# A change to a kernel

A Trainium2 kernel in raw Bass. Each change is traced through the code before it is run; then its result is given, and at the end why.

## The inputs

From the reference program:

~~~python
kernel_name = 'mk_adj_preln_d2_adj_r2_2f3a7f'
~~~

The reference program's inputs, by name, type and shape:

~~~text
x: float32 [4096, 128]
adj: float32 [4096, 4096]
L0_gnn_weight: float32 [128, 128]
L0_gnn_bias: float32 [128]
L1_gnn_weight: float32 [256, 128]
L1_gnn_bias: float32 [128]
~~~

## The kernel

This version passes the check below. Parts that the changes do not touch are left out, as marked.

~~~python
from contextlib import ExitStack
import numpy as np
import concourse.bass as bass
from concourse import mybir
F32 = mybir.dt.float32
F32R = mybir.dt.float32r
I32 = mybir.dt.int32
ACT = mybir.ActivationFunctionType
ALU = mybir.AluOpType
AX_X = mybir.AxisListType.X
P = 128
N = 4096
D = 128
TILES = N // P
BLOCK = 1024
BLOCKS = N // BLOCK
BT = BLOCK // P
PAIRS = TILES // 2
BANK = 512
HALVES = BLOCK // BANK
UNIT = 2 * BLOCK
SLOTS = 8
HI_BUFS, LO_BUFS = 4, 4
LAYER_UNITS = BLOCKS * PAIRS
LN_EPS = 1e-5
MIN_NORM = 1e-15
BALL = float(np.float32(1.0 - 1e-5))
ATANH_CLIP = float(np.float32(1.0 - 1e-7))
ATANH_BALL = float(0.5 * (np.log1p(np.float64(np.float32(BALL))) - np.log1p(-np.float64(np.float32(BALL)))))
SERIES_BELOW = 0.3
SERIES = [1.0 / (2 * k + 1) for k in range(1, 8)]
KEPT_ORDER = [8, 9, 10, 11, 0, 1, 2, 3, 4, 5, 6, 7, 12, 13, 14, 15]
PLAIN_ORDER = list(range(PAIRS))
KEPT_LOADS = list(range(0, 8))
W0T, W0, W1_SELF, W1_AGG, EYE, CENTER, CONSTS = range(7)
def two_layers(nc, x, x_t, adj_units, consts, bias0, bias1, out):
    with ExitStack() as ctx:
        def sb(name, shape, dt=F32):
            return ctx.enter_context(nc.sbuf_tensor(name, shape, dt))
        def sem(name):
            return ctx.enter_context(nc.semaphore(name))
        ring = sb("ring", [P, SLOTS, UNIT])
        adj_hi = sb("adj_hi", [P, HI_BUFS, UNIT], F32R)
        adj_lo = sb("adj_lo", [P, LO_BUFS, UNIT], F32R)
        x_rows = sb("x_rows", [P, TILES, D])
        h_rows = sb("h_rows", [P, TILES, D])
        feat_hi = sb("feat_hi", [P, TILES, D], F32R)
        feat_lo = sb("feat_lo", [P, TILES, D], F32R)
        tmp_a = sb("tmp_a", [P, BT, D])
        tmp_b = sb("tmp_b", [P, BT, D])
        tmp_c = sb("tmp_c", [P, BT, D])
        cst = sb("cst", [P, CONSTS, D])
        b0_col = sb("b0_col", [P, 1])
        b0_row = sb("b0_row", [P, D])
        b1_row = sb("b1_row", [P, D])
        ones = sb("ones", [P, P])
        b0_sq = sb("b0_sq", [P, 1])
        v_col = sb("v_col", [P, 1])
        bs = sb("bs", [P, 8])
        bn6 = sb("bn6", [P, TILES, 6])
        mv = sb("mv", [P, TILES, 2])
        S = 40
        sc = sb("sc", [P, S, TILES])
        root_tmp = sb("root_tmp", [P, 3, TILES])
        ps_ = sb("ps_", [P, 16, BT])
        half_b = sb("half_b", [P, 2, BT])
        mhalf_b = sb("mhalf_b", [P, BT])
        psum = ctx.enter_context(nc.psum_tensor("psum", [P, 8, BANK], F32))
        turned = psum[:, 4:6, :].rearrange("p a b -> p (a b)")
        prod = psum[:, 6:8, :].rearrange("p a b -> p (a b)")
        const_loaded = sem("const_loaded")
        xt_loaded = [sem(f"xt_loaded{c}") for c in range(BLOCKS)]
        x_loaded = sem("x_loaded")
        slot_loaded = [sem(f"slot_loaded{s}") for s in range(SLOTS)]
        made = sem("made")
        setup_v = sem("setup_v")
# ... lines 77 to 80 left out
        relued = sem("relued")
        squared = sem("squared")
        projected = sem("projected")
        kept = sem("kept")
        reduced = sem("reduced")
        row_v = sem("row_v")
        row_a = sem("row_a")
        tangent = sem("tangent")
        feat_hi_ready = sem("feat_hi_ready")
        feat_lo_ready = sem("feat_lo_ready")
        hi_ready = sem("hi_ready")
        lo_ready = sem("lo_ready")
        unit_done = sem("unit_done")
# ... lines 94 to 101 left out
        stored = sem("stored")
        ident = cst[:, EYE, :]
        def ring_pair(slot):
            return ring[:, slot, :]
        xt_sb = ring[:, 6:8, :].rearrange("p a b -> p (a b)")
        ut = [ring[:, 5, i * BLOCK:(i + 1) * BLOCK] for i in range(2)]
        ut_sq = [ring[:, 4, i * BLOCK:(i + 1) * BLOCK] for i in range(2)]
        mx_sq = [tmp_a, tmp_b]
        cen = psum[:, 0:2, :].rearrange("p a b -> p (a b)")
        u_norm2 = psum[:, 2, 0:TILES]
        mx_dot_b = psum[:, 3, 0:TILES]
        setup_ps = psum[:, 0, 0:2]
        block = ctx.enter_context(nc.Block())
        @block.sync
        def _(sp):
            sp.dma_start(cst[:, :, :], consts).then_inc(const_loaded, 16)
            sp.dma_start(b0_col[:, :], bias0.rearrange("(d a) -> d a", a=1)).then_inc(const_loaded, 16)
            sp.dma_start(b0_row[:, :], bias0.rearrange("(a d) -> a d", a=1).broadcast_to([P, D])).then_inc(const_loaded, 16)
            sp.dma_start(b1_row[:, :], bias1.rearrange("(a d) -> a d", a=1).broadcast_to([P, D])).then_inc(const_loaded, 16)
            for c in range(BLOCKS):
                sp.dma_start(xt_sb[:, c * BLOCK:(c + 1) * BLOCK], x_t[:, c * BLOCK:(c + 1) * BLOCK]).then_inc(xt_loaded[c], 16)
            sp.dma_start(x_rows[:, :, :], x.rearrange("(t p) d -> p t d", p=P)).then_inc(x_loaded, 16)
            def load(slot, unit):
                sp.dma_start(ring_pair(slot), adj_units[unit]).then_inc(slot_loaded[slot], 16)
            for u in range(4):
                load(u, u)
            sp.wait_ge(projected, BLOCKS)
            for u in range(4, SLOTS):
                load(u, u)
            for u in range(SLOTS, PAIRS):
                sp.wait_ge(lo_ready, u - SLOTS + 1)
                load(u % SLOTS, u)
            with sp.Fori(1, BLOCKS) as b:
                for u in range(PAIRS):
                    sp.wait_ge(lo_ready, b * PAIRS + (u - SLOTS + 1))
                    load(u % SLOTS, b * PAIRS + u)
            for k in KEPT_LOADS:
                sp.wait_ge(lo_ready, LAYER_UNITS + k % 4 + 1 + 4 * (k // 4))
                load(k % 4, (BLOCKS - 1) * PAIRS + k)
            with sp.Fori(1, BLOCKS) as b:
                for u in range(PAIRS):
                    sp.wait_ge(lo_ready, b * PAIRS + (LAYER_UNITS + u - SLOTS + 1))
                    load(u % SLOTS, b * (-PAIRS) + ((BLOCKS - 1) * PAIRS + u))
        @block.gpsimd
        def _(pool):
            nc.gpsimd.memset(ones[:, :], 1.0).then_inc(made, 1)
            nc.gpsimd.memset(half_b[:, :, :], 0.5).then_inc(made, 1)
            nc.gpsimd.memset(mhalf_b[:, :], -0.5).then_inc(made, 1)
            pool.wait_ge(made, 3)
            pool.wait_ge(setup_v, 3)
            nc.gpsimd.tensor_tensor(bs[:, 1:2], bs[:, 0:1], half_b[:, 0, 0:1], ALU.pow).then_inc(setup_g, 1)
            with pool.Fori(1, BLOCKS + 1) as b:
                pool.wait_ge(post_v, (b - 1) * POST_V + POSTV["sums"])
                nc.gpsimd.tensor_tensor(ps_[:, 2:4, :], ps_[:, 0:2, :], half_b[:, :, :], ALU.pow).then_inc(post_g, 1)
                pool.wait_ge(post_v, (b - 1) * POST_V + POSTV["var"])
                nc.gpsimd.tensor_tensor(ps_[:, 12, :], ps_[:, 11, :], mhalf_b[:, :], ALU.pow).then_inc(post_g, 1)
        @block.tensor
        def _(pe):
            pe.wait_ge(const_loaded, 64)
            pe.wait_ge(made, 3)
            pe.wait_ge(setup_v, 1)
            nc.tensor.matmul(setup_ps[:, 0:1], cst[:, W0, :], b0_col[:, :], start=True, stop=True)
            nc.tensor.matmul(setup_ps[:, 1:2], ones[:, :], b0_sq[:, :], start=True, stop=True).then_inc(setup_p, 1)
            pe.wait_ge(setup_v, 3)
            def center(c):
                pe.wait_ge(xt_loaded[c], 16)
                if c:
                    pe.wait_ge(relued, c)
                for h in range(HALVES):
                    q = slice(h * BANK, (h + 1) * BANK)
                    mm = nc.tensor.matmul(cen[:, q], cst[:, CENTER, :], xt_sb[:, c * BLOCK + h * BANK:c * BLOCK + (h + 1) * BANK],
                                          start=True, stop=True)
                mm.then_inc(centered, 1)
            def project(c):
                mx = turned if c % 2 == 0 else prod
                pe.wait_ge(relued, c + 1)
                if c >= 2:
                    pe.wait_ge(kept, 2 * (c - 1))
                for t in range(BT):
                    ut_t = ut[c % 2][:, t * P:(t + 1) * P]
                    nc.tensor.matmul(mx[:, t * D:(t + 1) * D], ut_t, cst[:, W0T, :], start=True, stop=True)
                    n = c * BT + t
                    nc.tensor.matmul(mx_dot_b[:, n:n + 1], ut_t, v_col[:, :], start=True, stop=True)
                pe.wait_ge(squared, c + 1)
                for t in range(BT):
                    n = c * BT + t
                    mm = nc.tensor.matmul(u_norm2[:, n:n + 1], ut_sq[c % 2][:, t * P:(t + 1) * P], ones[:, 0:1], start=True, stop=True)
                mm.then_inc(projected, 1)
            center(0)
            for c in range(BLOCKS):
                if c + 1 < BLOCKS:
                    center(c + 1)
                project(c)
            def multiply(n0, b, order, feat_waits, hooks):
                acc0 = (b % 2) * HALVES
                for u, k in enumerate(order):
                    if u in hooks:
                        hooks[u]()
                    if k in feat_waits:
                        pe.wait_ge(feat_hi_ready, feat_waits[k])
                        pe.wait_ge(feat_lo_ready, feat_waits[k])
                    hb, lb = u % HI_BUFS, u % LO_BUFS
                    for part, ready, buf in (("hi", hi_ready, adj_hi[:, hb, :]), ("lo", lo_ready, adj_lo[:, lb, :])):
                        pe.wait_ge(ready, n0 + u + 1)
                        for e in range(2):
                            for w in ((feat_hi, feat_lo) if part == "hi" else (feat_hi,)):
                                for h in range(HALVES):
                                    mm = nc.tensor.matmul(psum[:, acc0 + h, :], w[:, 2 * k + e, :],
                                                          buf[:, e * BLOCK + h * BANK:e * BLOCK + (h + 1) * BANK],
                                                          start=(u == 0 and part == "hi" and e == 0 and w is feat_hi),
                                                          stop=(u == PAIRS - 1 and part == "lo" and e == 1))
                    mm.then_inc(unit_done, 1)
            def turn(src, waits):
                for s, v in waits:
                    pe.wait_ge(s, v)
                for t in range(BT):
                    mm = nc.tensor.transpose(turned[:, t * P:(t + 1) * P], src[:, t, :], ident)
                mm.then_inc(turn_done, 1)
            pe.wait_ge(kept, 2 * BLOCKS)
            pe.wait_ge(row_v, ROW["sums"])
            multiply(0, 0, PLAIN_ORDER, {0: 1, 4: 2, 8: 3, 12: 4}, {})
            with pe.Fori(1, BLOCKS) as b:
                multiply(b * PAIRS, b, PLAIN_ORDER, {}, {
                    1: lambda: turn(tmp_a, [(acc_read, b)])})
            multiply(LAYER_UNITS, 0, KEPT_ORDER, {8: BLOCKS + 1, 0: BLOCKS + 2, 4: BLOCKS + 3, 12: BLOCKS + 4}, {
                1: lambda: turn(tmp_a, [(acc_read, BLOCKS)])})
            def last_products(n):
                pe.wait_ge(last_a, 2 * n)
                for t in range(BT):
                    nc.tensor.matmul(prod[:, t * D:(t + 1) * D], tmp_b[:, t, :], cst[:, W1_SELF, :], start=True, stop=False)
                    mm = nc.tensor.matmul(prod[:, t * D:(t + 1) * D], tmp_a[:, t, :], cst[:, W1_AGG, :], start=False, stop=True)
                mm.then_inc(last_p, 1)
            with pe.Fori(1, BLOCKS) as b:
                multiply(b * PAIRS + LAYER_UNITS, b, PLAIN_ORDER, {}, {
                    1: lambda: turn(tmp_c, [(last_v, (b - 1) * LAST_V + LASTV["h"])]),
                    3: lambda: last_products(b)})
            turn(tmp_c, [(last_v, (BLOCKS - 1) * LAST_V + LASTV["h"])])
            last_products(BLOCKS)
        @block.scalar
        def _(act):
            act.wait_ge(setup_v, 4)
            nc.scalar.activation(bs[:, 3:4], bs[:, 2:3], ACT.Tanh).then_inc(setup_a, 1)
            for c in range(BLOCKS + 1):
                if c < BLOCKS:
                    act.wait_ge(centered, c + 1)
                    if c >= 2:
                        act.wait_ge(projected, c - 1)
                    nc.scalar.activation(ut[c % 2], cen, ACT.Relu).then_inc(relued, 1)
                    act.wait_ge(relued, c + 1)
                    nc.scalar.activation(ut_sq[c % 2], ut[c % 2], ACT.Square).then_inc(squared, 1)
                if c:
                    k = c - 1
                    mx = turned if k % 2 == 0 else prod
                    act.wait_ge(projected, k + 1)
                    nc.scalar.activation(h_rows[:, k * BT:(k + 1) * BT, :].rearrange("p t d -> p (t d)"), mx, ACT.Copy).then_inc(kept, 1)
                    if k >= 2:
                        act.wait_ge(reduced, k - 1)
                    nc.scalar.activation(mx_sq[k % 2][:, :, :].rearrange("p t d -> p (t d)"), mx, ACT.Square).then_inc(kept, 1)
            act.wait_ge(row_v, ROW["ln1_in"])
            nc.scalar.activation(sc[:, 9, :], sc[:, 8, :], ACT.Ln).then_inc(row_a, 1)
            act.wait_ge(row_v, ROW["tanh_in"])
            nc.scalar.activation(sc[:, 11, :], sc[:, 10, :], ACT.Tanh).then_inc(row_a, 1)
            act.wait_ge(row_v, ROW["ln2_in"])
            nc.scalar.activation(sc[:, 13, :], sc[:, 12, :], ACT.Ln).then_inc(row_a, 1)
            def split_hi(n, u, slot, loads, first=False):
                if loads is not None:
                    act.wait_ge(slot_loaded[slot], loads * 16)
                if not first:
                    act.wait_ge(unit_done, n - HI_BUFS + 1)
                nc.scalar.activation(adj_hi[:, u % HI_BUFS, :], ring_pair(slot), ACT.Copy).then_inc(hi_ready, 1)
            def copy_acc(count_before, dst, b):
                act.wait_ge(unit_done, count_before)
                acc = psum[:, ((b - 1) % 2) * HALVES:((b - 1) % 2) * HALVES + HALVES, :] if isinstance(b, int) else \
                    psum[:, bass.ds(((b + 1) % 2) * HALVES, HALVES), :]
                return nc.scalar.activation(dst[:, :, :].rearrange("p t d -> p (t d)"), acc.rearrange("p a b -> p (a b)"), ACT.Copy)
            for u, k in enumerate(PLAIN_ORDER):
                if u % 4 == 0:
                    c = u // 4
                    rows = slice(c * BT, (c + 1) * BT)
                    act.wait_ge(tangent, c + 1)
                    nc.scalar.activation(feat_hi[:, rows, :], h_rows[:, rows, :], ACT.Copy).then_inc(feat_hi_ready, 1)
                split_hi(u, u, u % SLOTS, u // SLOTS + 1, first=u < HI_BUFS)
            nc.scalar.activation(bs[:, 7:8], bs[:, 2:3], ACT.Tanh).then_inc(setup_a, 1)
            def post(b, step):
                base = (b - 1) * POST_A
                if step == 0:
                    i = copy_acc(b * PAIRS, tmp_a, b)
                    i.then_inc(acc_read, 1)
                elif step == 1:
                    act.wait_ge(turn_done, b)
                    nc.scalar.activation(tmp_b[:, :, :].rearrange("p t d -> p (t d)"), turned, ACT.Square).then_inc(post_a, 1)
                elif step == 2:
                    nc.scalar.activation(tmp_c[:, :, :].rearrange("p t d -> p (t d)"), turned, ACT.Relu).then_inc(post_a, 1)
                elif step == 3:
                    act.wait_ge(post_a, base + 2)
                    nc.scalar.activation(tmp_a[:, :, :].rearrange("p t d -> p (t d)"),
                                         tmp_c[:, :, :].rearrange("p t d -> p (t d)"), ACT.Square).then_inc(post_a, 1)
                elif step == 4:
                    act.wait_ge(post_v, (b - 1) * POST_V + POSTV["tanh_in"])
                    nc.scalar.activation(ps_[:, 8, :], ps_[:, 7, :], ACT.Tanh).then_inc(post_a, 1)
            POST_AT = {3: [0], 5: [1], 6: [2, 3], 11: [4]}
            with act.Fori(1, BLOCKS) as b:
                for u in range(PAIRS):
                    for step in POST_AT.get(u, []):
                        post(b, step)
                    split_hi(b * PAIRS + u, u, u % SLOTS, b * 2 + (u // SLOTS + 1))
            def feat_split(c, count):
                rows = slice(c * BT, (c + 1) * BT)
                nc.scalar.activation(feat_hi[:, rows, :], h_rows[:, rows, :], ACT.Relu).then_inc(feat_hi_ready, 1)
            PRE = 2 * BLOCKS
            for u, k in enumerate(KEPT_ORDER):
                n = LAYER_UNITS + u
                if u == 0:
                    act.wait_ge(unit_done, LAYER_UNITS - 4)
                    act.wait_ge(post_v, (BLOCKS - 2) * POST_V + POSTV["h"])
                    feat_split(2, 1)
                if u == 1:
# ... lines 319 to 326 left out
                if u == 13:
                    act.wait_ge(post_v, (BLOCKS - 1) * POST_V + POSTV["h"])
                    feat_split(3, 4)
            def last(b, step):
                if step == 0:
                    copy_acc(b * PAIRS + LAYER_UNITS, tmp_a, b).then_inc(last_a, 1)
                elif step == 1:
                    act.wait_ge(turn_done, b + BLOCKS)
                    nc.scalar.activation(tmp_b[:, :, :].rearrange("p t d -> p (t d)"), turned, ACT.Copy).then_inc(last_a, 1)
                else:
                    act.wait_ge(last_v, (b - 1) * LAST_V + LASTV["y"])
                    act.dma_start(out_blocks[b * -1 + BLOCKS], tmp_c[:, :, :]).then_inc(stored, 16)
            out_blocks = out.rearrange("(g t p) d -> g p t d", p=P, t=BT)
            LAST_AT = {3: 0, 5: 1, 11: 2}
# ... lines 341 to 347 left out
            for step in range(3):
                last(BLOCKS, step)
            act.wait_ge(stored, 16 * BLOCKS)
        @block.vector
        def _(dve):
            V = nc.vector
            def steps(s, names):
                state = {"n": 0}
                def done(ins, name=None):
                    ins.then_inc(s, 1)
                    state["n"] += 1
                    if name:
                        assert names[name] == state["n"], (name, state["n"])
                    return state["n"]
                return done
            dve.wait_ge(const_loaded, 64)
            V.tensor_tensor(b0_sq[:, :], b0_col[:, :], b0_col[:, :], ALU.mult).then_inc(setup_v, 1)
            dve.wait_ge(setup_p, 1)
            V.tensor_copy(v_col[:, :], setup_ps[:, 0:1]).then_inc(setup_v, 1)
            V.tensor_copy(bs[:, 0:1], setup_ps[:, 1:2]).then_inc(setup_v, 1)
            dve.wait_ge(setup_g, 1)
            V.tensor_scalar(bs[:, 2:3], bs[:, 1:2], MIN_NORM, None, ALU.max).then_inc(setup_v, 1)
            dve.wait_ge(setup_a, 1)
            V.tensor_scalar(bs[:, 4:5], bs[:, 3:4], BALL, None, ALU.min).then_inc(setup_v, 1)
            dve.wait_ge(setup_v, 5)
            V.reciprocal(bs[:, 5:6], bs[:, 2:3]).then_inc(setup_v, 1)
            V.tensor_tensor(bs[:, 6:7], bs[:, 4:5], bs[:, 4:5], ALU.mult).then_inc(setup_v, 1)
            dve.wait_ge(setup_v, 6)
            V.tensor_tensor(bs[:, 0:1], bs[:, 4:5], bs[:, 5:6], ALU.mult).then_inc(setup_v, 1)
            cb, y2 = bs[:, 0:1], bs[:, 6:7]
            dve.wait_ge(setup_v, 8)
            done = steps(row_v, ROW)
            dve.wait_ge(x_loaded, 16)
            for t in range(TILES):
                i = V.bn_stats(bn6[:, t, :], x_rows[:, t, :])
            done(i, "bn")
            dve.wait_ge(row_v, ROW["bn"])
            for t in range(TILES):
                i = V.bn_aggr(mv[:, t, :], bn6[:, t, :])
            done(i, "aggr")
            for c in range(BLOCKS):
                dve.wait_ge(kept, 2 * (c + 1))
                V.tensor_reduce(sc[:, 2, c * BT:(c + 1) * BT], mx_sq[c % 2][:, :, :], AX_X, ALU.add).then_inc(reduced, 1)
            dve.wait_ge(row_v, ROW["aggr"])
            V.tensor_scalar(sc[:, 0, :], mv[:, :, 1], LN_EPS, None, ALU.add)
            dve.wait_ge(projected, BLOCKS)
            V.tensor_copy(sc[:, 1, :], u_norm2)
            MB = sc[:, 14, :]
            dve.wait_ge(reduced, BLOCKS)
            done(V.tensor_copy(MB, mx_dot_b), "sums")
            def r(i):
                return sc[:, i, :]
            def need(n):
                dve.wait_ge(row_v, n)
            def artanh(w, ratio, t, ln_name, ln_out, ln_count):
                done(V.tensor_scalar(r(t), r(w), -1.0, 1.0, ALU.mult, ALU.add))
                n = done(V.tensor_tensor(r(t + 3), r(w), r(w), ALU.mult))
                need(n)
# ... lines 406 to 441 left out
            RSTD, UN, MN_ = r(3), r(4), r(5)
# ... lines 443 to 454 left out
            done(V.tensor_tensor(r(10), r(22), r(27), ALU.mult), "tanh_in")
# ... lines 456 to 461 left out
            PN = r(30)
# ... lines 463 to 492 left out
            done(V.tensor_scalar(r(6), r(21), 0.0, None, ALU.max), "zn2")
# ... lines 494 to 499 left out
            n = done(V.reciprocal(r(20), r(39)))
            artanh(19, 12, 23, "ln2_in", 13, 3)
            n = done(V.tensor_tensor(r(21), r(27), r(20), ALU.mult))
            need(n)
            done(V.tensor_tensor(r(22), r(21), r(33), ALU.mult))
            n = done(V.tensor_tensor(r(35), r(21), r(34), ALU.mult))
            need(n)
            done(V.tensor_tensor(r(36), r(22), r(32), ALU.mult))
            n = done(V.tensor_scalar(r(37), r(35), cb, None, ALU.mult))
            need(n)
            def split_lo(n, u, slot, first=False):
                dve.wait_ge(hi_ready, n + 1)
                if not first:
                    dve.wait_ge(unit_done, n - LO_BUFS + 1)
                V.tensor_tensor(adj_lo[:, u % LO_BUFS, :], ring_pair(slot), adj_hi[:, u % HI_BUFS, :].bitcast(F32),
                                ALU.subtract).then_inc(lo_ready, 1)
            bias_part = [tmp_a, tmp_b]
            def tangent_of(c):
                rows = slice(c * BT, (c + 1) * BT)
                V.tensor_tensor(bias_part[c % 2][:, :, :], b0_row[:, None, :].broadcast_to([P, BT, D]),
                                r(37)[:, rows, None].broadcast_to([P, BT, D]), ALU.mult).then_inc(row_v, 1)
                need(ROW_END + c + 1)
                for t in range(BT):
                    j = c * BT + t
                    i = V.scalar_tensor_tensor(out=h_rows[:, j, :], in0=h_rows[:, j, :], scalar=sc[:, 36, j:j + 1],
                                               in1=bias_part[c % 2][:, t, :], op0=ALU.mult, op1=ALU.add)
                i.then_inc(tangent, 1)
            def tangent_lo(c):
                rows = slice(c * BT, (c + 1) * BT)
                dve.wait_ge(feat_hi_ready, c + 1)
                V.tensor_tensor(feat_lo[:, rows, :], h_rows[:, rows, :], feat_hi[:, rows, :].bitcast(F32),
                                ALU.subtract).then_inc(feat_lo_ready, 1)
            ROW_END = n
            assert ROW_END == ROW["end"], ROW_END
            tangent_of(0)
            tangent_lo(0)
            for u in range(PAIRS):
                split_lo(u, u, u % SLOTS, first=u < LO_BUFS)
                if u % 4 == 0 and u // 4 + 1 < BLOCKS:
                    tangent_of(u // 4 + 1)
                if u % 4 == 3 and u // 4 + 1 < BLOCKS:
                    tangent_lo(u // 4 + 1)
            def post(b, step):
                v0, a0, g0 = (b - 1) * POST_V, (b - 1) * POST_A, (b - 1) * 2
                t0 = (b - 1) * BT
                q = lambda i: ps_[:, i, :]
                def did(ins, name):
                    ins.then_inc(post_v, 1)
                if step == 0:
                    dve.wait_ge(post_a, a0 + 1)
                    did(V.tensor_reduce(q(0), tmp_b[:, :, :], AX_X, ALU.add), "s2")
                elif step == 1:
                    dve.wait_ge(post_a, a0 + 3)
                    did(V.tensor_reduce(q(1), tmp_a[:, :, :], AX_X, ALU.add), "sums")
                elif step == 2:
                    dve.wait_ge(post_g, g0 + 1)
                    did(V.tensor_scalar(q(4), q(2), MIN_NORM, None, ALU.max), "un")
                    did(V.tensor_scalar(q(5), q(2), ATANH_BALL, None, ALU.min), "clipped")
                    dve.wait_ge(post_v, v0 + 4)
                    did(V.reciprocal(q(6), q(4)), "run")
                    dve.wait_ge(post_v, v0 + 5)
                    did(V.tensor_tensor(q(9), q(5), q(6), ALU.mult), "c1")
                    dve.wait_ge(post_v, v0 + 6)
                    did(V.tensor_tensor(q(10), q(9), q(3), ALU.mult), "rn0")
                    dve.wait_ge(post_v, v0 + 7)
                    did(V.tensor_scalar(q(7), q(10), MIN_NORM, None, ALU.max), "tanh_in")
                elif step == 3:
                    dve.wait_ge(post_v, v0 + 8)
                    did(V.reciprocal(q(13), q(7)), "rrn")
                    dve.wait_ge(post_v, v0 + 9)
                    did(V.tensor_tensor(q(14), q(13), q(9), ALU.mult), "c2")
                    dve.wait_ge(post_v, v0 + 10)
                    dve.wait_ge(post_a, a0 + 4)
                    did(V.scalar_tensor_tensor(out=q(15), in0=q(8), scalar=BALL, in1=q(14), op0=ALU.min, op1=ALU.mult), "c")
                    dve.wait_ge(post_v, v0 + 11)
                    for t in range(BT):
                        i = V.scalar_tensor_tensor(out=x_rows[:, t0 + t, :], in0=tmp_c[:, t, :], scalar=ps_[:, 15, t:t + 1],
                                                   in1=x_rows[:, t0 + t, :], op0=ALU.mult, op1=ALU.add)
                    did(i, "x1")
                elif step == 4:
                    for t in range(BT):
                        i = V.bn_stats(bn6[:, t, :], x_rows[:, t0 + t, :])
                    did(i, "bn")
                elif step == 5:
                    for t in range(BT):
                        i = V.bn_aggr(mv[:, t, :], bn6[:, t, :])
                    did(i, "aggr")
                    dve.wait_ge(post_v, v0 + 14)
                    did(V.tensor_scalar(q(11), mv[:, 0:BT, 1], LN_EPS, None, ALU.add), "var")
                elif step == 6:
                    dve.wait_ge(post_g, g0 + 2)
                    for t in range(BT):
                        i = V.tensor_scalar(h_rows[:, t0 + t, :], x_rows[:, t0 + t, :], mv[:, t, 0:1], ps_[:, 12, t:t + 1],
                                            ALU.subtract, ALU.mult)
                    did(i, "h")
            def before_post(b, step):
                if step in (4, 5):
                    dve.wait_ge(post_v, (b - 1) * POST_V + {4: 12, 5: 13}[step])
            POST_AT = {5: 0, 6: 1, 8: 2, 11: 3, 12: 4, 13: 5, 15: 6}
            with dve.Fori(1, BLOCKS) as b:
                for u in range(PAIRS):
                    before_post(b, POST_AT.get(u))
                    split_lo(b * PAIRS + u, u, u % SLOTS)
                    if u in POST_AT:
                        post(b, POST_AT[u])
            def feat_split(c, count):
                rows = slice(c * BT, (c + 1) * BT)
                dve.wait_ge(feat_hi_ready, BLOCKS + count)
                V.scalar_tensor_tensor(out=feat_lo[:, rows, :].rearrange("p t d -> p (t d)"),
                                       in0=h_rows[:, rows, :].rearrange("p t d -> p (t d)"), scalar=0.0,
                                       in1=feat_hi[:, rows, :].bitcast(F32).rearrange("p t d -> p (t d)"),
                                       op0=ALU.max, op1=ALU.subtract).then_inc(feat_lo_ready, 1)
            for u, k in enumerate(KEPT_ORDER):
                if u == 0:
                    feat_split(2, 1)
# ... lines 615 to 625 left out
            def last(b, step):
                v0 = (b - 1) * LAST_V
                rows = bass.ds(b * -BT + TILES, BT) if not isinstance(b, int) else slice(TILES - b * BT, TILES - b * BT + BT)
                if step == 0:
                    V.tensor_scalar(tmp_c[:, :, :], h_rows[:, rows, :], 0.0, None, ALU.max).then_inc(last_v, 1)
                else:
                    dve.wait_ge(last_p, b)
                    V.tensor_tensor(tmp_c[:, :, :], prod.rearrange("p (t d) -> p t d", d=D),
                                    b1_row[:, None, :].broadcast_to([P, BT, D]), ALU.add).then_inc(last_v, 1)
                    dve.wait_ge(last_v, v0 + 2)
                    V.scalar_tensor_tensor(out=tmp_c[:, :, :].rearrange("p t d -> p (t d)"),
                                           in0=tmp_c[:, :, :].rearrange("p t d -> p (t d)"), scalar=0.0,
                                           in1=x_rows[:, rows, :].rearrange("p t d -> p (t d)"),
                                           op0=ALU.max, op1=ALU.add).then_inc(last_v, 1)
            with dve.Fori(1, BLOCKS) as b:
                for u in range(PAIRS):
                    split_lo(b * PAIRS + (LAYER_UNITS + u), u, u % SLOTS)
                    if u == 0:
                        last(b, 0)
                    if u == 8:
                        last(b, 1)
                dve.wait_ge(stored, b * 16)
            last(BLOCKS, 0)
            last(BLOCKS, 1)
ROW = {"bn": 1, "aggr": 2, "sums": 3, "roots": 15, "ln1_in": 27, "tanh_in": 40, "zn2": 64, "zn": 76, "ln2_in": 83, "end": 100}
POSTV = {"sums": 2, "tanh_in": 8, "var": 15, "h": 16}
POST_V, POST_A = 16, 4
LASTV = {"h": 1, "y": 3}
LAST_V = 3
KEPT_POST_AT = {5: 0, 6: 1, 8: 2, 9: 3, 10: 4, 11: 5, 12: 6}
def kernel(x, adj, L0_gnn_weight, L0_gnn_bias, L1_gnn_weight, L1_gnn_bias):
    import concourse.bacc as bacc
    from concourse.bass_utils import run_bass_kernel_spmd
    x, adj, w0, w1 = (np.ascontiguousarray(a) for a in (x, adj, L0_gnn_weight, L1_gnn_weight))
    units = adj.reshape(BLOCKS, BLOCK, PAIRS, 2, P).transpose(0, 2, 4, 3, 1)
    units = np.ascontiguousarray(units).reshape(LAYER_UNITS, P, UNIT)
    eye = np.eye(D, dtype=np.float32)
    center = eye - np.float32(1.0 / D)
    consts = np.ascontiguousarray(np.stack([w0.T, w0, w1[:D], w1[D:], eye, center], axis=1))
    arrays = {
        "x": x, "x_t": np.ascontiguousarray(x.T), "adj_units": units, "consts": consts,
        "bias0": np.ascontiguousarray(L0_gnn_bias), "bias1": np.ascontiguousarray(L1_gnn_bias),
    }
    nc = bacc.Bacc("TRN2", target_bir_lowering=False, num_devices=1, dynamic_dma_scratch_size=1024)
    args = [nc.dram_tensor(k, a.shape, mybir.dt.from_np(a.dtype), kind="ExternalInput").ap() for k, a in arrays.items()]
    args.append(nc.dram_tensor("out", (N, D), F32, kind="ExternalOutput").ap())
    two_layers(nc, *args)
    got = run_bass_kernel_spmd(nc, [arrays], core_ids=[0])
    return got.results[0]["out"]
~~~

## The check

Each version is built for the chip and then run in the instruction-level simulator with its race detector on. The run must end, and the outputs must be finite and agree with the reference within bounds. A version can fail by a data race, a semaphore race, a deadlock, NaN or inf, wrong values, a read of memory that it has not written, or a refusal by the build. The simulator fills memory that was never written with NaN and refuses most reads of bytes that still belong to an earlier tile.

## Change 1, to the kernel above

~~~diff
--- before.py
+++ after.py
@@ -27,8 +27,8 @@
 BALL = float(np.float32(1.0 - 1e-5))
 ATANH_CLIP = float(np.float32(1.0 - 1e-7))
 ATANH_BALL = float(0.5 * (np.log1p(np.float64(np.float32(BALL))) - np.log1p(-np.float64(np.float32(BALL)))))
-SERIES_BELOW = 0.3
-SERIES = [1.0 / (2 * k + 1) for k in range(1, 8)]
+SERIES_BELOW = 0.2
+SERIES = [1.0 / (2 * k + 1) for k in range(1, 6)]
 KEPT_ORDER = [8, 9, 10, 11, 0, 1, 2, 3, 4, 5, 6, 7, 12, 13, 14, 15]
 PLAIN_ORDER = list(range(PAIRS))
 KEPT_LOADS = list(range(0, 8))
@@ -55,12 +55,13 @@
         b1_row = sb("b1_row", [P, D])
         ones = sb("ones", [P, P])
         b0_sq = sb("b0_sq", [P, 1])
-        v_col = sb("v_col", [P, 1])
+        w0t_v = sb("w0t_v", [P, D + 1])
         bs = sb("bs", [P, 8])
         bn6 = sb("bn6", [P, TILES, 6])
         mv = sb("mv", [P, TILES, 2])
         S = 40
         sc = sb("sc", [P, S, TILES])
+        row_sums = sb("row_sums", [P, TILES, 2])
         root_tmp = sb("root_tmp", [P, 3, TILES])
         ps_ = sb("ps_", [P, 16, BT])
         half_b = sb("half_b", [P, 2, BT])
@@ -107,9 +108,9 @@
         ut = [ring[:, 5, i * BLOCK:(i + 1) * BLOCK] for i in range(2)]
         ut_sq = [ring[:, 4, i * BLOCK:(i + 1) * BLOCK] for i in range(2)]
         mx_sq = [tmp_a, tmp_b]
-        cen = psum[:, 0:2, :].rearrange("p a b -> p (a b)")
-        u_norm2 = psum[:, 2, 0:TILES]
-        mx_dot_b = psum[:, 3, 0:TILES]
+        cen = [psum[:, 2 * i:2 * i + 2, :].rearrange("p a b -> p (a b)") for i in range(2)]
+        mx_all = psum[:, 4:8, :].rearrange("p a (i c) -> p (a i) c", c=2 * D)
+        mx = mx_all[:, :, 0:D]
         setup_ps = psum[:, 0, 0:2]
         block = ctx.enter_context(nc.Block())
         @block.sync
@@ -165,27 +166,24 @@
             pe.wait_ge(setup_v, 3)
             def center(c):
                 pe.wait_ge(xt_loaded[c], 16)
-                if c:
-                    pe.wait_ge(relued, c)
+                if c >= 2:
+                    pe.wait_ge(relued, c - 1)
                 for h in range(HALVES):
                     q = slice(h * BANK, (h + 1) * BANK)
-                    mm = nc.tensor.matmul(cen[:, q], cst[:, CENTER, :], xt_sb[:, c * BLOCK + h * BANK:c * BLOCK + (h + 1) * BANK],
+                    mm = nc.tensor.matmul(cen[c % 2][:, q], cst[:, CENTER, :], xt_sb[:, c * BLOCK + h * BANK:c * BLOCK + (h + 1) * BANK],
                                           start=True, stop=True)
                 mm.then_inc(centered, 1)
             def project(c):
-                mx = turned if c % 2 == 0 else prod
                 pe.wait_ge(relued, c + 1)
-                if c >= 2:
-                    pe.wait_ge(kept, 2 * (c - 1))
+                if c == 0:
+                    pe.wait_ge(setup_v, 3)
+                else:
+                    pe.wait_ge(kept, 3 * c)
                 for t in range(BT):
-                    ut_t = ut[c % 2][:, t * P:(t + 1) * P]
-                    nc.tensor.matmul(mx[:, t * D:(t + 1) * D], ut_t, cst[:, W0T, :], start=True, stop=True)
-                    n = c * BT + t
-                    nc.tensor.matmul(mx_dot_b[:, n:n + 1], ut_t, v_col[:, :], start=True, stop=True)
+                    nc.tensor.matmul(mx_all[:, t, 0:D + 1], ut[c % 2][:, t * P:(t + 1) * P], w0t_v[:, :], start=True, stop=True)
                 pe.wait_ge(squared, c + 1)
                 for t in range(BT):
-                    n = c * BT + t
-                    mm = nc.tensor.matmul(u_norm2[:, n:n + 1], ut_sq[c % 2][:, t * P:(t + 1) * P], ones[:, 0:1], start=True, stop=True)
+                    mm = nc.tensor.matmul(mx_all[:, t, D + 1:D + 2], ut_sq[c % 2][:, t * P:(t + 1) * P], ones[:, 0:1], start=True, stop=True)
                 mm.then_inc(projected, 1)
             center(0)
             for c in range(BLOCKS):
@@ -217,13 +215,12 @@
                 for t in range(BT):
                     mm = nc.tensor.transpose(turned[:, t * P:(t + 1) * P], src[:, t, :], ident)
                 mm.then_inc(turn_done, 1)
-            pe.wait_ge(kept, 2 * BLOCKS)
-            pe.wait_ge(row_v, ROW["sums"])
-            multiply(0, 0, PLAIN_ORDER, {0: 1, 4: 2, 8: 3, 12: 4}, {})
+            pe.wait_ge(kept, 3 * BLOCKS)
+            multiply(0, 0, PLAIN_ORDER, {g // 2: i + 1 for i, g in enumerate(GROUPS[:-1])}, {})
             with pe.Fori(1, BLOCKS) as b:
                 multiply(b * PAIRS, b, PLAIN_ORDER, {}, {
                     1: lambda: turn(tmp_a, [(acc_read, b)])})
-            multiply(LAYER_UNITS, 0, KEPT_ORDER, {8: BLOCKS + 1, 0: BLOCKS + 2, 4: BLOCKS + 3, 12: BLOCKS + 4}, {
+            multiply(LAYER_UNITS, 0, KEPT_ORDER, {8: NG + 1, 0: NG + 2, 4: NG + 3, 12: NG + 4}, {
                 1: lambda: turn(tmp_a, [(acc_read, BLOCKS)])})
             def last_products(n):
                 pe.wait_ge(last_a, 2 * n)
@@ -239,6 +236,12 @@
             last_products(BLOCKS)
         @block.scalar
         def _(act):
+            def split_hi(n, u, slot, loads, first=False):
+                if loads is not None:
+                    act.wait_ge(slot_loaded[slot], loads * 16)
+                if not first:
+                    act.wait_ge(unit_done, n - HI_BUFS + 1)
+                nc.scalar.activation(adj_hi[:, u % HI_BUFS, :], ring_pair(slot), ACT.Copy).then_inc(hi_ready, 1)
             act.wait_ge(setup_v, 4)
             nc.scalar.activation(bs[:, 3:4], bs[:, 2:3], ACT.Tanh).then_inc(setup_a, 1)
             for c in range(BLOCKS + 1):
@@ -246,41 +249,38 @@
                     act.wait_ge(centered, c + 1)
                     if c >= 2:
                         act.wait_ge(projected, c - 1)
-                    nc.scalar.activation(ut[c % 2], cen, ACT.Relu).then_inc(relued, 1)
+                    nc.scalar.activation(ut[c % 2], cen[c % 2], ACT.Relu).then_inc(relued, 1)
                     act.wait_ge(relued, c + 1)
                     nc.scalar.activation(ut_sq[c % 2], ut[c % 2], ACT.Square).then_inc(squared, 1)
                 if c:
                     k = c - 1
-                    mx = turned if k % 2 == 0 else prod
                     act.wait_ge(projected, k + 1)
-                    nc.scalar.activation(h_rows[:, k * BT:(k + 1) * BT, :].rearrange("p t d -> p (t d)"), mx, ACT.Copy).then_inc(kept, 1)
+                    nc.scalar.activation(h_rows[:, k * BT:(k + 1) * BT, :], mx, ACT.Copy).then_inc(kept, 1)
                     if k >= 2:
                         act.wait_ge(reduced, k - 1)
-                    nc.scalar.activation(mx_sq[k % 2][:, :, :].rearrange("p t d -> p (t d)"), mx, ACT.Square).then_inc(kept, 1)
+                    nc.scalar.activation(mx_sq[k % 2][:, :, :], mx, ACT.Square).then_inc(kept, 1)
+                    nc.scalar.activation(row_sums[:, k * BT:(k + 1) * BT, :], mx_all[:, :, D:D + 2], ACT.Copy).then_inc(kept, 1)
+            for u in range(HI_BUFS):
+                split_hi(u, u, u, 1, first=True)
             act.wait_ge(row_v, ROW["ln1_in"])
             nc.scalar.activation(sc[:, 9, :], sc[:, 8, :], ACT.Ln).then_inc(row_a, 1)
             act.wait_ge(row_v, ROW["tanh_in"])
             nc.scalar.activation(sc[:, 11, :], sc[:, 10, :], ACT.Tanh).then_inc(row_a, 1)
             act.wait_ge(row_v, ROW["ln2_in"])
             nc.scalar.activation(sc[:, 13, :], sc[:, 12, :], ACT.Ln).then_inc(row_a, 1)
-            def split_hi(n, u, slot, loads, first=False):
-                if loads is not None:
-                    act.wait_ge(slot_loaded[slot], loads * 16)
-                if not first:
-                    act.wait_ge(unit_done, n - HI_BUFS + 1)
-                nc.scalar.activation(adj_hi[:, u % HI_BUFS, :], ring_pair(slot), ACT.Copy).then_inc(hi_ready, 1)
             def copy_acc(count_before, dst, b):
                 act.wait_ge(unit_done, count_before)
                 acc = psum[:, ((b - 1) % 2) * HALVES:((b - 1) % 2) * HALVES + HALVES, :] if isinstance(b, int) else \
                     psum[:, bass.ds(((b + 1) % 2) * HALVES, HALVES), :]
                 return nc.scalar.activation(dst[:, :, :].rearrange("p t d -> p (t d)"), acc.rearrange("p a b -> p (a b)"), ACT.Copy)
-            for u, k in enumerate(PLAIN_ORDER):
-                if u % 4 == 0:
-                    c = u // 4
-                    rows = slice(c * BT, (c + 1) * BT)
-                    act.wait_ge(tangent, c + 1)
-                    nc.scalar.activation(feat_hi[:, rows, :], h_rows[:, rows, :], ACT.Copy).then_inc(feat_hi_ready, 1)
-                split_hi(u, u, u % SLOTS, u // SLOTS + 1, first=u < HI_BUFS)
+            for u in range(HI_BUFS, PAIRS + HI_BUFS):
+                if u - HI_BUFS in GROUP_AT:
+                    for g in GROUP_AT[u - HI_BUFS]:
+                        rows = slice(GROUPS[g], GROUPS[g + 1])
+                        act.wait_ge(tangent, g + 1)
+                        nc.scalar.activation(feat_hi[:, rows, :], h_rows[:, rows, :], ACT.Copy).then_inc(feat_hi_ready, 1)
+                if u < PAIRS:
+                    split_hi(u, u, u % SLOTS, u // SLOTS + 1)
             nc.scalar.activation(bs[:, 7:8], bs[:, 2:3], ACT.Tanh).then_inc(setup_a, 1)
             def post(b, step):
                 base = (b - 1) * POST_A
@@ -360,10 +360,17 @@
                         assert names[name] == state["n"], (name, state["n"])
                     return state["n"]
                 return done
+            def split_lo(n, u, slot, first=False):
+                dve.wait_ge(hi_ready, n + 1)
+                if not first:
+                    dve.wait_ge(unit_done, n - LO_BUFS + 1)
+                V.tensor_tensor(adj_lo[:, u % LO_BUFS, :], ring_pair(slot), adj_hi[:, u % HI_BUFS, :].bitcast(F32),
+                                ALU.subtract).then_inc(lo_ready, 1)
             dve.wait_ge(const_loaded, 64)
             V.tensor_tensor(b0_sq[:, :], b0_col[:, :], b0_col[:, :], ALU.mult).then_inc(setup_v, 1)
             dve.wait_ge(setup_p, 1)
-            V.tensor_copy(v_col[:, :], setup_ps[:, 0:1]).then_inc(setup_v, 1)
+            V.tensor_copy(w0t_v[:, D:D + 1], setup_ps[:, 0:1])
+            V.tensor_copy(w0t_v[:, 0:D], cst[:, W0T, :]).then_inc(setup_v, 1)
             V.tensor_copy(bs[:, 0:1], setup_ps[:, 1:2]).then_inc(setup_v, 1)
             dve.wait_ge(setup_g, 1)
             V.tensor_scalar(bs[:, 2:3], bs[:, 1:2], MIN_NORM, None, ALU.max).then_inc(setup_v, 1)
@@ -377,24 +384,27 @@
             cb, y2 = bs[:, 0:1], bs[:, 6:7]
             dve.wait_ge(setup_v, 8)
             done = steps(row_v, ROW)
-            dve.wait_ge(x_loaded, 16)
-            for t in range(TILES):
-                i = V.bn_stats(bn6[:, t, :], x_rows[:, t, :])
-            done(i, "bn")
-            dve.wait_ge(row_v, ROW["bn"])
-            for t in range(TILES):
-                i = V.bn_aggr(mv[:, t, :], bn6[:, t, :])
+            MB = row_sums[:, :, 0]
+            for c in range(BLOCKS):
+                batch = slice(c * BT, (c + 1) * BT)
+                if c == 0:
+                    dve.wait_ge(x_loaded, 16)
+                for t in range(c * BT, (c + 1) * BT):
+                    i = V.bn_stats(bn6[:, t, :], x_rows[:, t, :])
+                done(i, f"bn{c}")
+                dve.wait_ge(kept, 3 * c + 2)
+                V.tensor_reduce(sc[:, 2, batch], mx_sq[c % 2][:, :, :], AX_X, ALU.add).then_inc(reduced, 1)
+                dve.wait_ge(row_v, ROW[f"bn{c}"])
+                for t in range(c * BT, (c + 1) * BT):
+                    i = V.bn_aggr(mv[:, t, :], bn6[:, t, :])
             done(i, "aggr")
-            for c in range(BLOCKS):
-                dve.wait_ge(kept, 2 * (c + 1))
-                V.tensor_reduce(sc[:, 2, c * BT:(c + 1) * BT], mx_sq[c % 2][:, :, :], AX_X, ALU.add).then_inc(reduced, 1)
+            for u in range(LO_BUFS):
+                split_lo(u, u, u, first=True)
             dve.wait_ge(row_v, ROW["aggr"])
-            V.tensor_scalar(sc[:, 0, :], mv[:, :, 1], LN_EPS, None, ALU.add)
-            dve.wait_ge(projected, BLOCKS)
-            V.tensor_copy(sc[:, 1, :], u_norm2)
-            MB = sc[:, 14, :]
             dve.wait_ge(reduced, BLOCKS)
-            done(V.tensor_copy(MB, mx_dot_b), "sums")
+            dve.wait_ge(kept, 3 * BLOCKS)
+            V.tensor_copy(sc[:, 1, :], row_sums[:, :, 1])
+            done(V.tensor_scalar(sc[:, 0, :], mv[:, :, 1], LN_EPS, None, ALU.add), "sums")
             def r(i):
                 return sc[:, i, :]
             def need(n):
@@ -507,38 +517,38 @@
             done(V.tensor_tensor(r(36), r(22), r(32), ALU.mult))
             n = done(V.tensor_scalar(r(37), r(35), cb, None, ALU.mult))
             need(n)
-            def split_lo(n, u, slot, first=False):
-                dve.wait_ge(hi_ready, n + 1)
-                if not first:
-                    dve.wait_ge(unit_done, n - LO_BUFS + 1)
-                V.tensor_tensor(adj_lo[:, u % LO_BUFS, :], ring_pair(slot), adj_hi[:, u % HI_BUFS, :].bitcast(F32),
-                                ALU.subtract).then_inc(lo_ready, 1)
             bias_part = [tmp_a, tmp_b]
-            def tangent_of(c):
-                rows = slice(c * BT, (c + 1) * BT)
-                V.tensor_tensor(bias_part[c % 2][:, :, :], b0_row[:, None, :].broadcast_to([P, BT, D]),
-                                r(37)[:, rows, None].broadcast_to([P, BT, D]), ALU.mult).then_inc(row_v, 1)
-                need(ROW_END + c + 1)
-                for t in range(BT):
-                    j = c * BT + t
+            def tangent_of(g):
+                rows, n = slice(GROUPS[g], GROUPS[g + 1]), GROUPS[g + 1] - GROUPS[g]
+                V.tensor_tensor(bias_part[g % 2][:, 0:n, :], b0_row[:, None, :].broadcast_to([P, n, D]),
+                                r(37)[:, rows, None].broadcast_to([P, n, D]), ALU.mult).then_inc(row_v, 1)
+                need(ROW_END + g + 1)
+                for t in range(n):
+                    j = GROUPS[g] + t
                     i = V.scalar_tensor_tensor(out=h_rows[:, j, :], in0=h_rows[:, j, :], scalar=sc[:, 36, j:j + 1],
-                                               in1=bias_part[c % 2][:, t, :], op0=ALU.mult, op1=ALU.add)
+                                               in1=bias_part[g % 2][:, t, :], op0=ALU.mult, op1=ALU.add)
                 i.then_inc(tangent, 1)
-            def tangent_lo(c):
-                rows = slice(c * BT, (c + 1) * BT)
-                dve.wait_ge(feat_hi_ready, c + 1)
+            def tangent_lo(g):
+                rows = slice(GROUPS[g], GROUPS[g + 1])
+                dve.wait_ge(feat_hi_ready, g + 1)
                 V.tensor_tensor(feat_lo[:, rows, :], h_rows[:, rows, :], feat_hi[:, rows, :].bitcast(F32),
                                 ALU.subtract).then_inc(feat_lo_ready, 1)
             ROW_END = n
             assert ROW_END == ROW["end"], ROW_END
             tangent_of(0)
+            tangent_of(1)
             tangent_lo(0)
-            for u in range(PAIRS):
-                split_lo(u, u, u % SLOTS, first=u < LO_BUFS)
-                if u % 4 == 0 and u // 4 + 1 < BLOCKS:
-                    tangent_of(u // 4 + 1)
-                if u % 4 == 3 and u // 4 + 1 < BLOCKS:
-                    tangent_lo(u // 4 + 1)
+            tangent_of(2)
+            tangent_lo(1)
+            for u in range(LO_BUFS, PAIRS):
+                split_lo(u, u, u % SLOTS)
+                if u - LO_BUFS == 0:
+                    tangent_lo(2)
+                for g in (3, 4):
+                    if u - LO_BUFS == {3: 1, 4: 4}[g]:
+                        tangent_of(g)
+                    if u - LO_BUFS == {3: 3, 4: 6}[g]:
+                        tangent_lo(g)
             def post(b, step):
                 v0, a0, g0 = (b - 1) * POST_V, (b - 1) * POST_A, (b - 1) * 2
                 t0 = (b - 1) * BT
@@ -604,7 +614,7 @@
                         post(b, POST_AT[u])
             def feat_split(c, count):
                 rows = slice(c * BT, (c + 1) * BT)
-                dve.wait_ge(feat_hi_ready, BLOCKS + count)
+                dve.wait_ge(feat_hi_ready, NG + count)
                 V.scalar_tensor_tensor(out=feat_lo[:, rows, :].rearrange("p t d -> p (t d)"),
                                        in0=h_rows[:, rows, :].rearrange("p t d -> p (t d)"), scalar=0.0,
                                        in1=feat_hi[:, rows, :].bitcast(F32).rearrange("p t d -> p (t d)"),
@@ -647,11 +657,15 @@
                 dve.wait_ge(stored, b * 16)
             last(BLOCKS, 0)
             last(BLOCKS, 1)
-ROW = {"bn": 1, "aggr": 2, "sums": 3, "roots": 15, "ln1_in": 27, "tanh_in": 40, "zn2": 64, "zn": 76, "ln2_in": 83, "end": 100}
+ROW = {"bn0": 1, "bn1": 2, "bn2": 3, "bn3": 4, "aggr": 5, "sums": 6, "roots": 18, "ln1_in": 30, "tanh_in": 41,
+       "zn2": 65, "zn": 77, "ln2_in": 84, "end": 99}
 POSTV = {"sums": 2, "tanh_in": 8, "var": 15, "h": 16}
 POST_V, POST_A = 16, 4
 LASTV = {"h": 1, "y": 3}
 LAST_V = 3
+GROUPS = [0, 2, 8, 16, 24, 32]
+GROUP_AT = {0: [0, 1], 1: [2], 4: [3], 7: [4]}
+NG = len(GROUPS) - 1
 KEPT_POST_AT = {5: 0, 6: 1, 8: 2, 9: 3, 10: 4, 11: 5, 12: 6}
 def kernel(x, adj, L0_gnn_weight, L0_gnn_bias, L1_gnn_weight, L1_gnn_bias):
     import concourse.bacc as bacc
~~~

### Trace

1. The hunks, in order.
- `SERIES_BELOW` 0.3 to 0.2; `SERIES` 7 terms to 5.
- `v_col` [P,1] becomes `w0t_v` [P,129]; new `row_sums` [P,32,2].
- `cen` becomes two PSUM pairs (banks 0-1, 2-3); `mx_all` is banks 4-7 as 8 pieces of 256 columns; `u_norm2` and `mx_dot_b` go.
- PE `center`/`project`: new waits on `relued` and `kept`, one 129-column matmul per tile.
- PE `multiply`: `kept` 12, the `row_v` wait removed, feature waits by `GROUPS`, `NG`.
- ACT: `split_hi` moved up, three `kept` per block, four early splits, `GROUP_AT`.
- DVE: `split_lo` moved up, `w0t_v` filled, statistics interleaved with reductions, `MB` in `row_sums`, tangents in 5 groups, `NG + count`.
- `ROW` renumbered; `GROUPS`, `GROUP_AT`, `NG` added at module level.

2. Series. The first omitted term relative to w is about 0.2^12/13, near 3e-10, below fp32 rounding. The bodies of `artanh` and the root helper are partly left out, so their op-by-op use of `SERIES` cannot be followed. The constants agree with one counted op per term: three more counted ops before "sums" give 15→18 and 27→30; two fewer terms give 40+3-2=41; 64→65, 76→77, 83→84; a second series gives 100+1-2=99. The term count stays odd, so an alternation between two rows would end on the same row.

3. Space. Growth is 512 bytes for `w0t_v` and 256 for `row_sums`. Large parts: ring 65536, adj 65536, rows and features 65536, tmps 12288, cst 3584, the small ones about 8.7 KB; total near 221,964 of 229,376. With the 1024-byte scratch the slack is about 6.2 KiB, so the growth is small against it.

4. `w0t_v`. Written by `V.tensor_copy(w0t_v[:, D:D+1], setup_ps[:, 0:1])` with no increment, then by the copy of `cst[:, W0T, :]` with `setup_v`, value 2. Is the first write covered? DVE is a strict FIFO, and the next two increments come from later DVE instructions; PE waits `setup_v` 3. `setup_ps` is written before `setup_p`, and `cst` is behind `const_loaded` 64. The total of `setup_v` stays 8. Covered.

5. center(0) writes banks 0-1 after `setup_v` 3, so both reads of `setup_ps` in bank 0 are over. center(1) writes banks 2-3 without waiting on `relued`; nothing used them before. center(2) waits `relued` 1, the read of `cen[0]`; center(3) waits `relued` 2, the read of `cen[1]`. ACT block c reads the pair c%2 after `centered` c+1. While ACT reads one pair, PE may write only the other, so no bank is shared.

6. `mx_all`. `(i c)` with c=256 gives i=2, and strides 512 and 256 merge to 8 pieces. Piece t covers columns 0..255 or 256..511 of bank 4+t//2; 129 or 1 output columns stay inside a bank. Each matmul has `start=True, stop=True`. Does the later norm matmul spoil the first result? The Trainium skill's PSUM page says the first matmul of a group clears bits over its bank, not data, and no group here accumulates later. Column 128 comes from `v`, column 129 from the norm; they are disjoint.

7. PE against ACT on banks 4-7. project(1) waits `kept` 3, project(2) 6, project(3) 9: the third increment of each block follows the `row_sums` copy, the last PSUM read. ACT reads only after `projected` k+1. No collision. Could this cycle? ACT trip 1 needs centered 2, issued before project(0), then projected 1, then gives kept 1..3. PE meanwhile does center(2) (relued 1) and waits kept 3. ACT trip 2 needs centered 3 and projected 1, then projected 2; kept 6. Trip 3 needs centered 4, issued before project(2), projected 2, then reduced 1 for k=2. Trip 4 needs projected 4 and reduced 2. It progresses.

8. `reduced`. DVE trip c waits `kept` 3c+2, which is the Square of block c. ACT overwrites `mx_sq[0]` at k=2 after reduced 1 and `mx_sq[1]` at k=3 after reduced 2. DVE trip 0 needs kept 2, which needs no `reduced`; trip 1 needs kept 5, also none. Closed.

9. Statistics. `row_v` counts bn0..bn3 = 1..4 and "aggr" 5. Each bn_aggr batch waits its own bn count. The unsignalled bn_aggr batches precede the signalled one in the FIFO, and `sc[:, 0, :]` is formed after `ROW["aggr"]`. `row_sums` is read after `kept` 12; the `sc[:, 1, :]` copy precedes the increment "sums"=6. `MB` is written by ACT and covered by the same wait. Whether unseen lines touch row 14 by number is not shown.

10. Removed `row_v` wait before `multiply(0,...)`. It protected DVE's reads of PSUM banks 2 and 3. Those reads no longer exist; the replacement reads are ACT's, closed by `kept` 12. Later multiply b=1 on banks 2-3 is after the same point.

11. Early splits. ACT splits units 0..3 after slots 0..3 load; SP issued those without waiting. SP loads slots 4..7 only after `projected` 4, by which time PE has read `xt_sb`, `ut` and `ut_sq`, and ACT's Square was waited by PE. DVE split_lo 0..3 wait hi_ready 1..4; all ACT needs before them, reduced 2 included, is issued by DVE earlier. `lo_ready` stays ordered for reloads.

12. Groups. Feature waits are {0:1, 1:2, 4:3, 8:4, 12:5}; pair k needs rows 2k and 2k+1, and rows 0-1, 2-7, 8-15, 16-23, 24-31 match. ACT at u=4: tangent 1, 2, then split_hi(4) waiting unit_done 1. DVE: tangent_of 0, 1, tangent_lo 0 (hi 1), tangent_of 2, tangent_lo 1 (hi 2). PE unit 0 can run, giving unit_done 1. ACT u=5: tangent 3, feat_hi 3, unit_done 2. DVE split_lo(4), tangent_lo 2. PE unit 4 gets feat 3.

13. Middle and end. DVE after split_lo(5) does tangent_of 3; after split_lo(7), which needs hi_ready 8 and so unit_done 4, tangent_lo 3 waits hi 4, which ACT gives at u=8 before split_hi(8). After split_lo(8) comes tangent_of 4; after split_lo(10) tangent_lo 4 waits hi 5, given at ACT u=11 before split_hi(11). PE unit 12 needs 5. For u=16..19 ACT does nothing. No cycle.

14. `bias_part` reuse. tangent_of(2) writes `tmp_a` after tangent_of(0)'s readers: `need(ROW_END + 2)` waits for an instruction issued behind them in the DVE FIFO. tangent_of(3) reuses `tmp_b` after `tangent_lo(1)` waited for feat_hi 2, which follows tangent 2. ACT's later write of `tmp_a` in `post` follows tangent 5. All ordered.

15. Second layer. Five increments of both feature semaphores precede, so NG+1..NG+4 = 6..9 match `feat_split` counts in the printed lines; the middle feat_split calls are left out, with unchanged arguments. The names `GROUPS` and `NG` exist before `kernel` is called.

16. Weighing: no fault follows from the printed lines. The riskiest new access is PE overwriting banks 4-7 in `project`, closed by `pe.wait_ge(kept, 3 * c)`. Residual doubt lies in the left-out `artanh` lines. The forecast is a pass.

Verdict before the run: it passes the check (chance of passing: 90 in 100).

### Result

The version passed the check.

## Why change 1 passed

A near version failed with a data race:

~~~text
PsumBankConflict: PSUM bank conflict (core 0): DVE READ(psum) and the earlier Activation READ(psum) both use PSUM bank 4, partitions 0-31, and nothing orders them: the earlier instruction is Activation instruction #7 and engine DVE is only synchronized with Activation instructions through #3.
Prior Instruction I-1676 : ACT Activation out=[dt.float32@tmp_a_set:[[1024, 128], [1, 1024]]] in=[dt.float32@psum_set+2048:[[4096, 128], [256, 8], [1, 128]], 0, 1, 0] func=ActivationFunctionType.Square  update:S[kept]++1
Current Instruction I-2127 : DVE TensorCopy wait:S[projected]>=1 out=[dt.float32@sc_set+32:[[1280, 128], [1, 8]]] in=[dt.float32@psum_set+2177:[[4096, 128], [256, 8]]] 
~~~

From that version to this one (the hunks that bear on the fault; one other is left out):

~~~diff
--- before.py
+++ after.py
@@ -62,4 +62,5 @@
         S = 40
         sc = sb("sc", [P, S, TILES])
+        row_sums = sb("row_sums", [P, TILES, 2])
         root_tmp = sb("root_tmp", [P, 3, TILES])
         ps_ = sb("ps_", [P, 16, BT])
@@ -178,6 +179,5 @@
                     pe.wait_ge(setup_v, 3)
                 else:
-                    pe.wait_ge(kept, 2 * c)
-                    pe.wait_ge(reduced, 2 * c - 1)
+                    pe.wait_ge(kept, 3 * c)
                 for t in range(BT):
                     nc.tensor.matmul(mx_all[:, t, 0:D + 1], ut[c % 2][:, t * P:(t + 1) * P], w0t_v[:, :], start=True, stop=True)
@@ -259,6 +258,7 @@
                     nc.scalar.activation(h_rows[:, k * BT:(k + 1) * BT, :], mx, ACT.Copy).then_inc(kept, 1)
                     if k >= 2:
-                        act.wait_ge(reduced, 2 * (k - 1))
+                        act.wait_ge(reduced, k - 1)
                     nc.scalar.activation(mx_sq[k % 2][:, :, :], mx, ACT.Square).then_inc(kept, 1)
+                    nc.scalar.activation(row_sums[:, k * BT:(k + 1) * BT, :], mx_all[:, :, D:D + 2], ACT.Copy).then_inc(kept, 1)
             for u in range(HI_BUFS):
                 split_hi(u, u, u, 1, first=True)
@@ -385,5 +385,5 @@
             dve.wait_ge(setup_v, 8)
             done = steps(row_v, ROW)
-            MB = sc[:, 14, :]
+            MB = row_sums[:, :, 0]
             for c in range(BLOCKS):
                 batch = slice(c * BT, (c + 1) * BT)
@@ -393,8 +393,5 @@
                     i = V.bn_stats(bn6[:, t, :], x_rows[:, t, :])
                 done(i, f"bn{c}")
-                dve.wait_ge(projected, c + 1)
-                V.tensor_copy(sc[:, 1, batch], mx_all[:, :, D + 1])
-                V.tensor_copy(MB[:, batch], mx_all[:, :, D]).then_inc(reduced, 1)
-                dve.wait_ge(kept, 2 * (c + 1))
+                dve.wait_ge(kept, 3 * c + 2)
                 V.tensor_reduce(sc[:, 2, batch], mx_sq[c % 2][:, :, :], AX_X, ALU.add).then_inc(reduced, 1)
                 dve.wait_ge(row_v, ROW[f"bn{c}"])
@@ -405,5 +402,7 @@
                 split_lo(u, u, u, first=True)
             dve.wait_ge(row_v, ROW["aggr"])
-            dve.wait_ge(reduced, 2 * BLOCKS)
+            dve.wait_ge(reduced, BLOCKS)
+            dve.wait_ge(kept, 3 * BLOCKS)
+            V.tensor_copy(sc[:, 1, :], row_sums[:, :, 1])
             done(V.tensor_scalar(sc[:, 0, :], mv[:, :, 1], LN_EPS, None, ALU.add), "sums")
             def r(i):
~~~

The risky place is the bank sharing that the new layout creates. `mx_all` puts the products, the bias dot product (column `D`) and the norm (column `D + 1`) in banks 4-7. ACT reads those banks with Copy and Square after `projected`. Any DVE read of the two extra columns released by `projected` alone could run beside them.

The near version had such a read: `V.tensor_copy(sc[:, 1, batch], mx_all[:, :, D + 1])` after `dve.wait_ge(projected, c + 1)`. Its message pairs that TensorCopy (I-2127) with ACT's Square into `tmp_a` (I-1676), both reading bank 4, with DVE synchronized only through Activation #3. Its `kept` wait came after the copies.

Here ACT itself does `nc.scalar.activation(row_sums[:, k * BT:(k + 1) * BT, :], mx_all[:, :, D:D + 2], ACT.Copy).then_inc(kept, 1)`, so in this phase only ACT reads banks 4-7. DVE reads SBUF `row_sums` after `dve.wait_ge(kept, 3 * BLOCKS)`, and PE rewrites the banks after `pe.wait_ge(kept, 3 * c)`.

The starting kernel kept these values in banks 2 and 3, apart from ACT's reads of banks 0-1 and 4-7. The rule comes from the message and from the Trainium skill's PSUM page: two engines on one bank and quadrant collide, read against read included, and the chip raises an error and may return wrong data.

The trace in hindsight. Step 10 came nearest, with "the replacement reads are ACT's"; step 9 adds the `kept` 12 wait for DVE. Neither asked whether DVE and ACT could read one bank together; step 7 tested only PE against ACT, and step 16 named PE's overwrite as the riskiest access, which is a real risk and is closed. The near run shows the other one.

Step 3's "the small ones about 8.7 KB" is the size before the change, 8,716 bytes. With the 768 bytes of growth they add up to 9,484 bytes, and the printed total 221,964 contains that figure.

Steps 2 and 9 left the helper bodies and row 14 open; the pass settles them: the asserts on the `ROW` counts held at the build, and the values agreed for the check's inputs. Step 15 rested partly on left-out `feat_split` calls, which also ran clean.

To carry over. When a layout change packs small results into the same PSUM banks as a large one, list every engine that reads those banks, reads against reads included, and check that either one engine does all the reading or a semaphore orders the readers.
